# A change to a kernel

A Trainium2 kernel in Tile. Each change is traced through the code before it is run; then its result is given, and at the end why.

## The inputs

From the reference program:

~~~python
kernel_name = 'mk_gnn_ffn_d1_gnn_r8_ab3d14'
~~~

The reference program's inputs, by name, type and shape:

~~~text
x: float32 [12500, 256]
src: int32 [212500]
dst: int32 [212500]
L0_gnn_W: float32 [256, 256]
L0_gnn_att_src: float32 [4, 64]
L0_gnn_att_dst: float32 [4, 64]
L0_gnn_bias: float32 [256]
L0_gnn_ln_gamma: float32 [256]
L0_gnn_ln_beta: float32 [256]
L0_ffn_Wr: float32 [256, 8]
L0_ffn_br: float32 [8]
L0_ffn_W1: float32 [8, 256, 512]
L0_ffn_b1: float32 [8, 512]
L0_ffn_W2: float32 [8, 512, 256]
L0_ffn_b2: float32 [8, 256]
L0_ffn_gamma: float32 [256]
L0_ffn_beta: float32 [256]
~~~

## The kernel

This version passes the check below. Parts that the changes do not touch are left out, as marked.

~~~python
import math
from contextlib import ExitStack
import concourse.bass as bass
import concourse.tile as tile
from concourse import mybir
from concourse._compat import with_exitstack
from concourse.masks import make_identity
F32 = mybir.dt.float32
BF16 = mybir.dt.bfloat16
I32 = mybir.dt.int32
AF = mybir.ActivationFunctionType
ALU = mybir.AluOpType
AX = mybir.AxisListType
PSUM = bass.MemoryType.PSUM
DRAM = bass.MemoryType.DRAM
P = 128
GN = 4
GE = 4
AHEAD = 3
TE = 18
UE = 6
EPS = 1e-5
SLOPE = 0.2
TOP_K = 2
CAPACITY_FACTOR = 1.25
@with_exitstack
def gnn_ffn_kernel(ctx: ExitStack, tc: tile.TileContext, x, src, dst, W, att_src, att_dst, bias,
                   g_gamma, g_beta, Wr, br, W1, b1, W2, b2, f_gamma, f_beta, out):
    nc = tc.nc
    N, D = x.shape
    E = src.shape[0]
    H, C = att_src.shape
    HC = H * C
    NX, _, F = W1.shape
    KD = D // P
    KF = F // P
    KH = HC // P
    C1 = C + 1
    MW = H * C1
    TW = MW + H
    NT = -(-N // P)
    NA = (NT + 1) * P
    groups = [list(range(t, min(t + GN, NT))) for t in range(0, NT, GN)]
    def rows(t):
        return min(P, N - t * P)
    ctx.enter_context(tc.manual_schedule())
    keep = ctx.enter_context(tc.tile_pool(name="keep", bufs=1))
    dram = ctx.enter_context(tc.tile_pool(name="dram", bufs=1, space=DRAM))
    table = dram.tile([N, TW], F32, name="table")
    target = dram.tile([N, 2 * H], F32, name="target")
    x1 = dram.tile([N, D], F32, name="x1")
    acc = [dram.tile([NA, MW], F32, name=f"acc{i}") for i in range(2)]
    def node_rows(t2d, ts, w):
        full = [t for t in ts if rows(t) == P]
        got = []
        if full:
            a = t2d[full[0] * P:(full[-1] + 1) * P, 0:w]
            got.append((P, 0, len(full), a.rearrange("(c p) d -> p c d", p=P)))
        if len(full) < len(ts):
            t = ts[-1]
            a = t2d[t * P:t * P + rows(t), 0:w]
            got.append((rows(t), len(full), len(ts), a.rearrange("(c p) d -> p c d", c=1)))
        return got
    def spans(ts):
        full = [t for t in ts if rows(t) == P]
        got = [(P, 0, len(full))] if full else []
        if len(full) < len(ts):
            got.append((rows(ts[-1]), len(full), len(ts)))
        return got
    def across(v, n):
# ... lines 71 to 128 stand in the diff
    nc.gpsimd.iota(i_pj, pattern=[[1, P]], base=0, channel_multiplier=-1)
    i_p = keep.tile([P, 1], I32, name="i_p")
    nc.gpsimd.iota(i_p, pattern=[[1, 1]], base=0, channel_multiplier=1)
    pcol = keep.tile([P, 1], F32, name="pcol")
    nc.vector.tensor_copy(pcol, i_p)
    eps = keep.tile([P, 1], F32, name="eps")
    nc.vector.memset(eps, EPS)
    ones_c = keep.tile([P, 1], F32, name="ones_c")
    nc.vector.memset(ones_c, 1.0)
    ones_r = keep.tile([1, P], F32, name="ones_r")
    nc.vector.memset(ones_r, 1.0)
    def moments(pool, mv, ts, get):
        bn = pool.tile([P, GN, 6], F32, name="bn")
        for j, t in enumerate(ts):
            r = rows(t)
            nc.vector.bn_stats(bn[:r, j, :], get(j, r))
            nc.vector.bn_aggr(mv[:r, j, :], bn[:r, j, :])
    def inverse_std(pool, rstd, mv, ts):
        std = pool.tile([P, GN], F32, name="std")
        for r, c0, c1 in spans(ts):
            nc.scalar.activation(std[:r, c0:c1], mv[:r, c0:c1, 1], AF.Sqrt, bias=eps[:r])
            nc.vector.reciprocal(rstd[:r, c0:c1], std[:r, c0:c1])
# ... lines 151 to 229 stand in the diff
        a = [pool.tile([P, GN, MW], F32, name=f"a{i}") for i in range(2)]
        for a_s, a_d in zip(a, sources):
            if a_d is not None:
                for r, c0, c1, a_r in node_rows(a_d, ts, MW):
                    nc.sync.dma_start(a_s[:r, c0:c1, :], a_r)
        xc = pool.tile([P, GN, D + 1], F32, name="xc")
        for r, c0, c1, a_r in node_rows(x, ts, D):
            nc.sync.dma_start(xc[:r, c0:c1, :D], a_r)
        return a[0], a[1], xc
    def nodes(pool, pm, a0, xc, ts):
        t0 = ts[0]
        den = pool.tile([P, GN, H], F32, name="den")
        for r, c0, c1 in spans(ts):
            av = a0[:r, c0:c1, :].rearrange("p t (h c) -> p t h c", h=H)
            nc.vector.tensor_scalar(den[:r, c0:c1, :], av[:, :, :, C], 1e-16, None, op0=ALU.add)
            nc.vector.reciprocal(den[:r, c0:c1, :], den[:r, c0:c1, :])
        yield
        o = pool.tile([P, GN, D], F32, name="o")
        ob = pool.tile([P, GN, D], F32, name="ob")
        for r, c0, c1 in spans(ts):
            n = c1 - c0
            av = a0[:r, c0:c1, :].rearrange("p t (h c) -> p t h c", h=H)
            nc.vector.tensor_tensor(
                o[:r, c0:c1, :].rearrange("p t (h c) -> p t h c", h=H), av[:, :, :, :C],
                den[:r, c0:c1, :, None].to_broadcast([r, n, H, C]), ALU.mult)
            nc.vector.tensor_add(ob[:r, c0:c1, :], o[:r, c0:c1, :],
                                 vec["bias"][:r, None, :].to_broadcast([r, n, D]))
        yield
        mv = pool.tile([P, GN, 2], F32, name="mvc")
        moments(pool, mv, ts, lambda j, r: ob[:r, j, :])
        yield
        rstd = pool.tile([P, GN], F32, name="rstdc")
        off = pool.tile([P, GN], F32, name="offc")
        inverse_std(pool, rstd, mv, ts)
        for r, c0, c1 in spans(ts):
            nc.vector.scalar_tensor_tensor(off[:r, c0:c1], mv[:r, c0:c1, 0], -1.0,
                                           rstd[:r, c0:c1], op0=ALU.mult, op1=ALU.mult)
        for j, t in enumerate(ts):
            r = rows(t)
            nc.scalar.activation(o[:r, j, :], ob[:r, j, :], AF.Identity, bias=off[:r, j:j + 1],
                                 scale=rstd[:r, j:j + 1])
        yield
        for r, c0, c1 in spans(ts):
            n = c1 - c0
            nc.vector.tensor_mul(ob[:r, c0:c1, :], o[:r, c0:c1, :],
                                 vec["gg"][:r, None, :].to_broadcast([r, n, D]))
            nc.vector.tensor_add(o[:r, c0:c1, :], ob[:r, c0:c1, :],
                                 vec["gb"][:r, None, :].to_broadcast([r, n, D]))
        yield
        mv2 = pool.tile([P, GN, 2], F32, name="mv2")
        for r, c0, c1 in spans(ts):
            nc.vector.scalar_tensor_tensor(
                xc[:r, c0:c1, :D], o[:r, c0:c1, :], 0.0, xc[:r, c0:c1, :D],
                op0=ALU.max, op1=ALU.add)
        moments(pool, mv2, ts, lambda j, r: xc[:r, j, :D])
        yield
        rstd2 = pool.tile([P, GN], F32, name="rstd2")
        inverse_std(pool, rstd2, mv2, ts)
        for r, c0, c1 in spans(ts):
            nc.vector.tensor_copy(stat[:r, t0 + c0:t0 + c1, 0], mv2[:r, c0:c1, 0])
            nc.vector.tensor_copy(stat[:r, t0 + c0:t0 + c1, 1], rstd2[:r, c0:c1])
            nc.vector.tensor_copy(xc[:r, c0:c1, D], mv2[:r, c0:c1, 0])
        for j, t in enumerate(ts):
            r = rows(t)
            nc.tensor.matmul(pm, stat[:r, t, 1:2], xc[:r, j, :], start=(t == 0),
                             stop=(t == NT - 1))
        for r, c0, c1, a in node_rows(x1, ts, D):
            nc.sync.dma_start(a, xc[:r, c0:c1, :D])
    def token_mean(pool, pm):
        sm = pool.tile([1, D + 1], F32, name="sm")
        nc.vector.tensor_copy(sm, pm)
        nc.vector.tensor_scalar(mean, sm[:, :D], sm[:, D:], 1.0 / N, op0=ALU.subtract,
                                op1=ALU.mult)
    CT = TE * P
# ... lines 304 to 364 stand in the diff
            nc.gpsimd.indirect_dma_start(
# ... lines 366 to 382 stand in the diff
        units = [(t, k0) for t in range(NT) for k0 in range(0, TE, UE)]
        with tc.tile_pool(name="pw", bufs=2) as pw, \
                tc.tile_pool(name="pwg", bufs=AH + 2) as pwg, \
                tc.tile_pool(name="pcw", bufs=2) as pcw, \
                tc.tile_pool(name="psb", bufs=1, space=PSUM) as psb, \
                tc.tile_pool(name="psa2", bufs=2, space=PSUM) as psa2, \
                tc.tile_pool(name="psw", bufs=2, space=PSUM) as psw, \
                tc.tile_pool(name="psc", bufs=1, space=PSUM) as psc:
            pm = psc.tile([1, D + 1], F32, name="pm")
            got, ohT, oh, ad, ms, po, group = {}, {}, {}, {}, {}, {}, {}
            def gather(u):
                t, k0 = u
                got[u] = pwg.tile([P, UE, TW], F32, name="rows_w")
                for k in range(UE):
                    nc.gpsimd.indirect_dma_start(
                        out=got[u][:, k, :], out_offset=None, in_=table,
                        in_offset=bass.IndirectOffsetOnAxis(ap=src_c[:, k0 + k, t:t + 1], axis=0))
            def across_rows(u):
                t, k0 = u
                pb_ = psb.tile([P, UE * P], F32, name="pb_")
                for o in range(0, UE * P, 512):
                    n = min(512, UE * P - o)
                    nc.tensor.matmul(pb_[:, o:o + n], ident_b[:, t:t + 1].to_broadcast([P, P]),
                                     wrow_b[:, k0 * P + o:k0 * P + o + n], start=True, stop=True)
                ohT[u] = pw.tile([P, UE * P], BF16, name="ohT", bufs=3)
                nc.vector.tensor_scalar(ohT[u], pb_, pcol, None, op0=ALU.is_equal)
            def targets(u):
                t, k0 = u
                ad[u] = psa2.tile([P, UW + UE * H], F32, name="ad")
                for k in range(UE):
                    nc.tensor.matmul(ad[u][:, k * (6 * H + 1):(k + 1) * (6 * H + 1)],
                                     ohT[u][:, k * P:(k + 1) * P], t3_all[:, t, :],
                                     start=True, stop=True)
                del ohT[u]
            def weights(u):
                rs = got[u]
                av = ad[u][:, :UW].rearrange("p (k v) -> p k v", k=UE)
                adv = pw.tile([P, UE, 2 * H], F32, name="adv")
                nc.vector.tensor_reduce(
                    adv, av[:, :, :6 * H].rearrange("p k (s v) -> p k v s", s=3), AX.X, ALU.add)
                z = pw.tile([P, UE, H], F32, name="zw")
                nc.vector.tensor_add(z, rs[:, :, MW:], adv[:, :, :H])
                z2 = pw.tile([P, UE, H], F32, name="z2w")
                nc.vector.scalar_tensor_tensor(z2, z, SLOPE, z, op0=ALU.mult, op1=ALU.max)
                z3 = pw.tile([P, UE, H], F32, name="z3w")
                nc.vector.tensor_sub(z3, z2, adv[:, :, H:])
                nc.scalar.activation(
                    ad[u][:, UW:].rearrange("p (k h) -> p k h", h=H), z3, AF.Exp)
            def edge_rows(u):
                av = ad[u][:, :UW].rearrange("p (k v) -> p k v", k=UE)
                oh[u] = pw.tile([P, UE, P], F32, name="oh", bufs=3)
                nc.vector.tensor_tensor(oh[u], jrow[:, None, :].to_broadcast([P, UE, P]),
                                        av[:, :, 6 * H:].to_broadcast([P, UE, P]), ALU.is_equal)
            def messages(u):
                ms[u] = pw.tile([P, UE, MW], F32, name="ms", bufs=3)
                pe = ad.pop(u)[:, UW:].rearrange("p (k h) -> p k h", h=H)
                nc.vector.tensor_tensor(
                    ms[u].rearrange("p t (h c) -> p t h c", h=H),
                    got.pop(u)[:, :, :MW].rearrange("p t (h c) -> p t h c", h=H),
                    pe[:, :, :, None].to_broadcast([P, UE, H, C1]), ALU.mult)
            def sums(u):
                t, k0 = u
                if k0 == 0:
                    po[t] = psw.tile([P, MW], F32, name="po_w")
                m, e = ms.pop(u), oh.pop(u)
# ... lines 448 to 452 left out
                g, j, r = t // GN, t % GN, rows(t)
                a0, a1, _ = group[g]
                nc.vector.tensor_add(a0[:r, j, :], po.pop(t)[:r], a1[:r, j, :])
# ... lines 456 to 462 left out
            for n in range(U + 1):
                if n + AH < U:
                    gather(units[n + AH])
                if n < U:
                    t, k0 = units[n]
                    if k0 == 0 and t % GN == 0:
                        group[t // GN] = node_tiles(pcw, groups[t // GN], None, table)
# ... lines 470 to 477 left out
                if n:
                    t, k0 = units[n - 1]
                    sums(units[n - 1])
                    if k0 + UE >= TE and t == groups[t // GN][-1]:
                        a0, _, xc = group.pop(t // GN)
                        running.append(nodes(pcw, pm, a0, xc, groups[t // GN]))
                running = [g for g in running if next(g, running) is None]
            while running:
                running = [g for g in running if next(g, running) is None]
            token_mean(pcw, pm)
    def by_scatter():
        with tc.tile_pool(name="pb1", bufs=1) as pb1, tc.tile_pool(name="pbg", bufs=AHEAD + 2) as pbg, \
                tc.tile_pool(name="pb", bufs=2) as pb, \
                tc.tile_pool(name="pss", bufs=2, space=PSUM) as pss, \
                tc.tile_pool(name="pso", bufs=4, space=PSUM) as pso:
            for ts in groups:
                for r, c0, c1, a in node_rows(target, ts, 2 * H):
                    nc.scalar.dma_start(a, tg_all[:r, ts[0] + c0:ts[0] + c1, :])
            per = NA // P
            zero = pb1.tile([P, 9 * MW], F32, name="zero")
            nc.gpsimd.memset(zero, 0.0)
            acc1 = acc[1].rearrange("(p k) d -> p (k d)", p=P)
            for k in range(0, per, 9):
                n = min(9, per - k) * MW
                nc.scalar.dma_start(acc1[:, k * MW:k * MW + n], zero[:, :n])
            nc.scalar.dma_start(acc[0][N:N + P, :], zero[:, :MW])
            for ts in groups:
                tc0 = pb.tile([P, GN, MW], F32, name="tc0")
                for (r, c0, c1, a), (_, _, _, a_o) in zip(node_rows(table, ts, MW),
                                                          node_rows(acc[0], ts, MW)):
                    nc.scalar.dma_start(tc0[:r, c0:c1, :], a)
                    nc.scalar.dma_start(a_o, tc0[:r, c0:c1, :])
            before = pb1.tile([P, P], F32, name="before")
            nc.vector.tensor_scalar(before, i_pj, 0.0, None, op0=ALU.is_lt)
            spare = pb1.tile([P, 1], F32, name="spare")
            nc.vector.tensor_scalar(spare, pcol, float(N), None, op0=ALU.add)
            TM = E // P
            ET = E - TM * P
            TA = TM + (1 if ET else 0)
            src_i = pb1.tile([P, TA], I32, name="src_g")
            dst_i = pb1.tile([P, TA], I32, name="dst_g")
            for t_i, e in ((src_i, src), (dst_i, dst)):
                if TM:
                    nc.scalar.dma_start(t_i[:, :TM], e[0:TM * P].rearrange("(p t) -> p t", p=P))
                if ET:
                    nc.scalar.dma_start(t_i[:ET, TM:TA], e[TM * P:E].rearrange("(p t) -> p t", t=1))
            dst_f = pb1.tile([P, TA], F32, name="dst_f")
            to_spare = pb1.tile([P, TA], F32, name="to_spare")
            for r, c0, c1 in ((P, 0, TM), (ET, TM, TA)):
                if r and c1 > c0:
                    nc.vector.tensor_copy(dst_f[:r, c0:c1], dst_i[:r, c0:c1])
                    nc.vector.tensor_scalar(to_spare[:r, c0:c1], dst_f[:r, c0:c1], -1.0, spare[:r],
                                            op0=ALU.mult, op1=ALU.add)
            egroups = [(P, list(range(t, min(t + GE, TM)))) for t in range(0, TM, GE)]
# ... lines 532 to 534 left out
            def gather(g, k):
# ... lines 536 to 538 left out
                if k == 0:
                    got[g] = (pbg.tile([P, GE, TW], F32, name="rows_s"),
                              pbg.tile([P, GE, 2 * H], F32, name="rows_t"))
                for to, table_, idx in ((got[g][0], table, src_i), (got[g][1], target, dst_i)):
                    nc.gpsimd.indirect_dma_start(
                        out=to[:r, k, :], out_offset=None, in_=table_,
                        in_offset=bass.IndirectOffsetOnAxis(ap=idx[:r, ts[k]:ts[k] + 1], axis=0))
            eq, where = {}, {}
            def equal_targets(g):
                r, ts = egroups[g]
                n, t0 = len(ts), ts[0]
                ps = pss.tile([P, GE, P], F32, name="ps")
                for k, t in enumerate(ts):
                    nc.tensor.transpose(ps[:, k, :r], dst_f[:r, t:t + 1].to_broadcast([r, P]),
                                        ident[:r, :r])
                eq[g] = pb.tile([P, GE, P], F32, name="eq", bufs=3)
                nc.vector.tensor_tensor(eq[g][:r, :n, :r], ps[:r, :n, :r],
                                        dst_f[:r, t0:t0 + n, None].to_broadcast([r, n, r]),
                                        ALU.is_equal)
                eb = pb.tile([P, GE, P], F32, name="eb")
                nc.vector.tensor_tensor(eb[:r, :n, :r], eq[g][:r, :n, :r],
                                        before[:r, None, :r].to_broadcast([r, n, r]), ALU.mult)
                cnt = pb.tile([P, GE], F32, name="cnt")
                nc.vector.tensor_reduce(cnt[:r, :n], eb[:r, :n, :r], AX.X, ALU.add)
                off = pb.tile([P, GE], F32, name="off")
                nc.vector.scalar_tensor_tensor(off[:r, :n], cnt[:r, :n], 0.0,
                                               to_spare[:r, t0:t0 + n], op0=ALU.is_gt, op1=ALU.mult)
                where[g] = pb.tile([P, GE], I32, name="where", bufs=3)
                nc.vector.tensor_tensor(where[g][:r, :n], off[:r, :n], dst_f[:r, t0:t0 + n], ALU.add)
            sums = {}
            def messages(g):
                r, ts = egroups[g]
                n = len(ts)
                rs, rt = got.pop(g)
                z = pb.tile([P, GE, H], F32, name="ze")
                nc.vector.tensor_add(z[:r, :n], rs[:r, :n, MW:], rt[:r, :n, :H])
                z2 = pb.tile([P, GE, H], F32, name="z2")
                nc.vector.scalar_tensor_tensor(z2[:r, :n], z[:r, :n], SLOPE, z[:r, :n],
                                               op0=ALU.mult, op1=ALU.max)
# ... lines 578 to 581 left out
                ms = pb.tile([P, GE, MW], F32, name="ms")
                nc.vector.tensor_tensor(
                    ms[:r, :n].rearrange("p t (h c) -> p t h c", h=H),
                    rs[:r, :n, :MW].rearrange("p t (h c) -> p t h c", h=H),
                    pe[:r, :n, :, None].to_broadcast([r, n, H, C1]), ALU.mult)
                sums[g] = pb.tile([P, GE, MW], F32, name="sums", bufs=3)
                e = eq.pop(g)
                for k in range(n):
                    po = pso.tile([P, MW], F32, name="po")
                    nc.tensor.matmul(po[:r], e[:r, k, :r], ms[:r, k, :], start=True, stop=True)
                    nc.scalar.copy(sums[g][:r, k, :], po[:r])
            def scatter(g, k):
# ... lines 594 to 596 left out
                nc.gpsimd.indirect_dma_start(
                    out=acc[ts[k] % 2],
                    out_offset=bass.IndirectOffsetOnAxis(ap=where[g][:r, k:k + 1], axis=0),
                    in_=sums[g][:r, k, :], in_offset=None, compute_op=ALU.add)
# ... lines 601 to 604 left out
            for g in range(len(egroups)):
# ... lines 606 to 612 left out
                del sums[g], where[g]
        with tc.tile_pool(name="pgc", bufs=2) as pgc, \
                tc.tile_pool(name="psg", bufs=1, space=PSUM) as psc:
            pm = psc.tile([1, D + 1], F32, name="pm")
            for ts in groups:
                a0, a1, xc = node_tiles(pgc, ts, *acc)
                for r, c0, c1 in spans(ts):
                    nc.vector.tensor_add(a0[:r, c0:c1, :], a0[:r, c0:c1, :], a1[:r, c0:c1, :])
                for _ in nodes(pgc, pm, a0, xc, ts):
                    pass
            token_mean(pgc, pm)
    ordered = nc.values_load(in_order, min_val=0, max_val=1)
# ... lines 625 to 628 left out
    first.close()
    w1s = keep.tile([P, TOP_K, KD, F], F32, name="w1s")
# ... lines 631 to 633 left out
    with tc.tile_pool(name="pr", bufs=1) as pr, tc.tile_pool(name="psr", bufs=1, space=PSUM) as psr:
        def row(name, *shape):
            return pr.tile([1, *shape], F32, name=name)
        p_mean = psr.tile([P, KD], F32, name="p_mean")
        for d in range(KD):
            nc.tensor.matmul(p_mean[:, d:d + 1], mean[:, d * P:(d + 1) * P], ones_r[:, 0:1],
                             start=True, stop=True)
        mean_c = pr.tile([P, KD], F32, name="mean_c")
        nc.vector.tensor_copy(mean_c, p_mean)
        p_lg = psr.tile([1, NX], F32, name="p_lg")
        for d in range(KD):
            nc.tensor.matmul(p_lg, mean_c[:, d:d + 1], Wr_sb[:, d, :],
                             start=(d == 0), stop=(d == KD - 1))
        lg = row("lg", NX)
        nc.vector.tensor_add(lg, p_lg, br_sb)
        def softmax(v, name):
            mx, sh, ex, sm, rc, res = (row(f"{name}{i}", n) for i, n in enumerate((1, NX, NX, 1, 1, NX)))
            nc.vector.tensor_reduce(mx, v, AX.X, ALU.max)
            nc.vector.tensor_scalar(sh, v, mx, None, op0=ALU.subtract)
            nc.scalar.activation(ex, sh, AF.Exp)
            nc.vector.tensor_reduce(sm, ex, AX.X, ALU.add)
            nc.vector.reciprocal(rc, sm)
            nc.vector.tensor_scalar(res, ex, rc, None, op0=ALU.mult)
            return res
        rw = softmax(lg, "sa")
        capacity = float(math.ceil(N * CAPACITY_FACTOR / NX))
        load = row("load", NX)
        nc.vector.tensor_scalar(load, rw, float(N), 1e-30, op0=ALU.mult, op1=ALU.max)
        il = row("il", NX)
        nc.vector.reciprocal(il, load)
        sc = row("sc", NX)
        nc.vector.tensor_scalar(sc, il, capacity, 1.0, op0=ALU.mult, op1=ALU.min)
        rs = row("rs", NX)
        nc.vector.tensor_mul(rs, rw, sc)
        v = softmax(rs, "sb")
        i_ej = pr.tile([1, NX, NX], I32, name="i_ej")
        nc.gpsimd.iota(i_ej, pattern=[[-1, NX], [1, NX]], base=0, channel_multiplier=0)
        earlier = row("earlier", NX, NX)
        nc.vector.tensor_scalar(earlier, i_ej, 0.0, None, op0=ALU.is_lt)
        i_e = pr.tile([1, NX], I32, name="i_e")
        nc.gpsimd.iota(i_e, pattern=[[1, NX]], base=0, channel_multiplier=0)
        number = row("number", NX)
        nc.vector.tensor_copy(number, i_e)
        vj = v[:, None, :].to_broadcast([1, NX, NX])
        ve = v[:, :, None].to_broadcast([1, NX, NX])
        gt, same, tied, ahead = (row(n, NX, NX) for n in ("gt", "same", "tied", "ahead"))
        nc.vector.tensor_tensor(gt, vj, ve, ALU.is_gt)
        nc.vector.tensor_tensor(same, vj, ve, ALU.is_equal)
        nc.vector.tensor_mul(tied, same, earlier)
        nc.vector.tensor_add(ahead, gt, tied)
        rank = row("rank", NX)
        nc.vector.tensor_reduce(rank, ahead, AX.X, ALU.add)
        oh = row("oh", TOP_K + 1, NX)
        prod = row("prod", 2 * TOP_K, NX)
        for k in range(TOP_K):
            nc.vector.tensor_scalar(oh[:, k, :], rank, float(k), None, op0=ALU.is_equal)
            nc.vector.tensor_mul(prod[:, k, :], oh[:, k, :], number)
            nc.vector.tensor_mul(prod[:, TOP_K + k, :], oh[:, k, :], v)
        ew = row("ew", 2 * TOP_K)
        nc.vector.tensor_reduce(ew, prod, AX.X, ALU.add)
        df, ed, dn = row("df", 1), row("ed", 1), row("dn", 1)
        nc.vector.tensor_sub(df, ew[:, 3:4], ew[:, 2:3])
        nc.scalar.activation(ed, df, AF.Exp)
        nc.vector.tensor_scalar(dn, ed, 1.0, None, op0=ALU.add)
        nc.vector.reciprocal(ew[:, 2:3], dn)
        nc.vector.tensor_mul(ew[:, 3:4], ed, ew[:, 2:3])
        wd = row("wd", NX)
        nc.vector.tensor_scalar(wd, oh[:, 0, :], ew[:, 2:3], None, op0=ALU.mult)
        nc.vector.scalar_tensor_tensor(oh[:, 2, :], oh[:, 1, :], ew[:, 3:4], wd,
                                       op0=ALU.mult, op1=ALU.add)
# ... lines 704 to 707 left out
        for w_s, w_d, kn in ((w1s, W1, KD), (w2s, W2, KF)):
            flat = w_d.rearrange("e r c -> (e r) c")
            for k in range(TOP_K):
                at = pr.tile([P, 1], F32, name="at", bufs=2)
                nc.vector.scalar_tensor_tensor(at, ewc[:, k:k + 1], float(kn * P), pcol,
                                               op0=ALU.mult, op1=ALU.add)
                for c in range(kn):
                    ix = pr.tile([P, 1], I32, name="ix", bufs=4)
                    nc.vector.tensor_scalar(ix, at, float(c * P), None, op0=ALU.add)
                    nc.gpsimd.indirect_dma_start(
                        out=w_s[:, k, c, :], out_offset=None, in_=flat,
                        in_offset=bass.IndirectOffsetOnAxis(ap=ix, axis=0))
        for k in range(TOP_K):
            nc.vector.tensor_scalar(w2s[:, k], w2s[:, k], ewc[:, TOP_K + k:TOP_K + k + 1], None,
                                    op0=ALU.mult)
# ... lines 723 to 728 left out
        for c in range(KF):
            nc.tensor.matmul(p_b1[:, c, :], b1_sb[:, c * P:(c + 1) * P], ohc[:, :TOP_K],
# ... lines 731 to 733 left out
        nc.vector.tensor_copy(wdc, ohc[:, TOP_K:].to_broadcast([NX, P]))
        p_b2 = psr.tile([P, D], F32, name="p_b2")
        nc.tensor.matmul(p_b2, wdc, b2_sb, start=True, stop=True)
        nc.vector.tensor_copy(b2w, p_b2)
    with tc.tile_pool(name="pd", bufs=2) as pd, \
            tc.tile_pool(name="pst", bufs=2, space=PSUM) as pst, \
            tc.tile_pool(name="psh", bufs=3, space=PSUM) as psh, \
            tc.tile_pool(name="psy", bufs=2, space=PSUM) as psy:
        ready = {}
        def tokens(i):
            ts = groups[i]
            if i + 2 < len(groups):
                xg[i + 2] = load_rows(pd, "xd", x1, groups[i + 2], 4)
            xd = xg[i]
            xf = pd.tile([P, GN, D], F32, name="xf")
            for j, t in enumerate(ts):
                r = rows(t)
                nc.vector.tensor_scalar(xf[:r, j, :], xd[:r, j, :], stat[:r, t, 0:1],
                                        stat[:r, t, 1:2], op0=ALU.subtract, op1=ALU.mult)
            xT = pd.tile([P, KD, GN * P], F32, name="xfT")
            for d in range(KD):
                pT = pst.tile([P, GN * P], F32, name="pTd")
                n = 0
                for j, t in enumerate(ts):
                    r = rows(t)
                    nc.tensor.transpose(pT[:, n:n + r], xf[:r, j, d * P:(d + 1) * P], ident[:r, :r])
                    n += r
                nc.vector.tensor_copy(xT[:, d, :n], pT[:, :n])
            xb = pd.tile([P, GN, D], F32, name="xb")
            for r, c0, c1 in spans(ts):
# ... lines 764 to 766 left out
        xg = {i: load_rows(pd, "xd", x1, ts, 4) for i, ts in enumerate(groups[:2])}
        tokens(0)
        for i, ts in enumerate(groups):
            xd = xg.pop(i)
            xT, xb, n = ready.pop(i)
            hT = pd.tile([P, TOP_K * KF, GN * P], F32, name="hT")
            for k in range(TOP_K):
                for c in range(KF):
                    ph = psh.tile([P, GN * P], F32, name="phd")
# ... lines 776 to 785 left out
                py = psy.tile([P, D], F32, name="py")
# ... lines 787 to 790 left out
            mv = pd.tile([P, GN, 2], F32, name="mvd")
            rstd = pd.tile([P, GN], F32, name="rstdd")
# ... lines 793 to 829 left out
~~~

## The check

Each version is built for the chip and then run in the instruction-level simulator with its race detector on. The run must end, and the outputs must be finite and agree with the reference within bounds. A version can fail by a data race, a semaphore race, a deadlock, NaN or inf, wrong values, a read of memory that it has not written, or a refusal by the build. The simulator fills memory that was never written with NaN and refuses most reads of bytes that still belong to an earlier tile. Tile gives a tile its slot at its first write; tiles of one tag take their slots in the order in which the code first writes them, while other ready work may be reordered; a deadlock over slots is found when the kernel is built.

## Change 1, to the kernel above

~~~diff
--- before.py
+++ after.py
@@ -71,58 +71,60 @@
         return bass.AP(tensor=v.tensor, offset=v.offset, ap=[[0, P], [1, n]])
     first = ExitStack()
     once = first.enter_context(tc.tile_pool(name="once", bufs=1))
-    W_sb = once.tile([P, KD, HC], F32, name="W_sb")
-    nc.sync.dma_start(W_sb, W.rearrange("(k p) f -> p k f", p=P))
+    early = ExitStack()
+    pa1 = early.enter_context(tc.tile_pool(name="pa1", bufs=1))
+    W_sb = pa1.tile([P, KD, HC], F32, name="W_sb")
+    nc.scalar.dma_start(W_sb, W.rearrange("(k p) f -> p k f", p=P))
+    att_c = pa1.tile([P, 2, KH], F32, name="att_c")
+    for s, att in enumerate((att_src, att_dst)):
+        with nc.allow_non_contiguous_dma(reason="one value of each row"):
+            nc.scalar.dma_start(att_c[:, s, :], bass.AP(tensor=att.tensor, offset=att.offset,
+                                                        ap=[[1, P], [P, KH]]))
     def load_rows(pool, name, of, ts, bufs):
         got = pool.tile([P, GN, D], F32, name=name, bufs=bufs)
         for r, c0, c1, a in node_rows(of, ts, D):
             nc.sync.dma_start(got[:r, c0:c1, :], a)
         return got
-    attbd = once.tile([P, KH, 2 * H], F32, name="attbd")
-    nc.vector.memset(attbd, 0.0)
-    for s, att in enumerate((att_src, att_dst)):
-        for h in range(H):
-            k, r = divmod(h * C, P)
-            nc.scalar.dma_start(attbd[r:r + C, k, s * H + h:s * H + h + 1],
-                                att[h, :].rearrange("(c o) -> c o", o=1))
+    pa = early.enter_context(tc.tile_pool(name="pa", bufs=3))
+    xg = {i: load_rows(pa, "xa", x, ts, 5) for i, ts in enumerate(groups[:4])}
     CE = -(-E // P)
     CE += -CE % 16
     NC_ = -(-E // CE)
     last_n = E - (NC_ - 1) * CE
     FAR = 2 * N + 2 * P
-    drow_i = once.tile([P, CE], I32, name="drow_i")
+    drow_i = pa1.tile([P, CE], I32, name="drow_i")
     nc.gpsimd.memset(drow_i, FAR)
     at = 0
     while at < NC_ - 1:
         n = NC_ - 1 - at
         n = n - n % 16 if n > 16 else n
-        nc.scalar.dma_start(drow_i[at:at + n, :],
-                            dst[at * CE:(at + n) * CE].rearrange("(p t) -> p t", p=n))
+        nc.sync.dma_start(drow_i[at:at + n, :],
+                          dst[at * CE:(at + n) * CE].rearrange("(p t) -> p t", p=n))
         at += n
-    nc.scalar.dma_start(drow_i[at:at + 1, :last_n],
-                        dst[at * CE:E].rearrange("(p t) -> p t", p=1))
-    ends_i = once.tile([P, 4], I32, name="ends_i")
+    nc.sync.dma_start(drow_i[at:at + 1, :last_n],
+                      dst[at * CE:E].rearrange("(p t) -> p t", p=1))
+    ends_i = pa1.tile([P, 4], I32, name="ends_i")
     nc.gpsimd.memset(ends_i, FAR)
     nc.gpsimd.memset(ends_i[:, 1:2], 0)
     with nc.allow_non_contiguous_dma(reason="one target of each row"):
         for col, at, row0, n in ((0, 0, 0, NC_), (1, CE - 1, 0, NC_ - 1), (1, E - 1, NC_ - 1, 1),
                                  (2, CE, 0, NC_ - 1), (3, CE - 1, 0, NC_ - 1)):
             if n:
-                nc.scalar.dma_start(ends_i[row0:row0 + n, col:col + 1],
-                                    bass.AP(tensor=dst.tensor, offset=dst.offset + at,
-                                            ap=[[CE, n], [1, 1]]))
+                nc.sync.dma_start(ends_i[row0:row0 + n, col:col + 1],
+                                  bass.AP(tensor=dst.tensor, offset=dst.offset + at,
+                                          ap=[[CE, n], [1, 1]]))
     vec = {}
     for name, v in (("bias", bias), ("gg", g_gamma), ("gb", g_beta), ("fg", f_gamma), ("fb", f_beta)):
         vec[name] = keep.tile([P, D], F32, name=f"v_{name}")
-        nc.scalar.dma_start(vec[name], across(v, D))
+        nc.sync.dma_start(vec[name], across(v, D))
     Wr_sb = keep.tile([P, KD, NX], F32, name="Wr_sb")
-    nc.scalar.dma_start(Wr_sb, Wr.rearrange("(k p) e -> p k e", p=P))
+    nc.sync.dma_start(Wr_sb, Wr.rearrange("(k p) e -> p k e", p=P))
     br_sb = keep.tile([1, NX], F32, name="br_sb")
-    nc.scalar.dma_start(br_sb, br.rearrange("(o e) -> o e", o=1))
+    nc.sync.dma_start(br_sb, br.rearrange("(o e) -> o e", o=1))
     b1_sb = keep.tile([NX, F], F32, name="b1_sb")
-    nc.scalar.dma_start(b1_sb, b1)
+    nc.sync.dma_start(b1_sb, b1)
     b2_sb = keep.tile([NX, D], F32, name="b2_sb")
-    nc.scalar.dma_start(b2_sb, b2)
+    nc.sync.dma_start(b2_sb, b2)
     ident = keep.tile([P, P], F32, name="ident")
     make_identity(nc, ident)
     i_pj = once.tile([P, P], I32, name="i_pj")
@@ -151,79 +153,144 @@
     def norm_stats(pool, mv, rstd, ts, get):
         moments(pool, mv, ts, get)
         inverse_std(pool, rstd, mv, ts)
+    ad_all = pa1.tile([P, NT, 2 * H], F32, name="ad_all")
+    nc.gpsimd.memset(ad_all[:, NT - 1, :], 0.0)
     tg_all = once.tile([P, NT, 2 * H], F32, name="tg_all")
     t3_all = once.tile([P, NT, 6 * H + 1], BF16, name="t3_all")
-    nc.gpsimd.memset(t3_all, 0.0)
     prow = once.tile([P, 1], F32, name="prow")
     nc.vector.tensor_scalar(prow, pcol, 1.0, None, op0=ALU.add)
-    nc.vector.tensor_copy(t3_all[:, :, 6 * H], prow.to_broadcast([P, NT]))
-    with tc.tile_pool(name="pa", bufs=3) as pa, tc.tile_pool(name="pa1", bufs=1) as pa1, \
-            tc.tile_pool(name="psa", bufs=2, space=PSUM) as psa:
-        WT = pa1.tile([P, KH, D], F32, name="WT")
+    psa = early.enter_context(tc.tile_pool(name="psa", bufs=2, space=PSUM))
+    attbd = pa1.tile([P, KH, 2 * H], F32, name="attbd")
+    nc.vector.memset(attbd, 0.0)
+    for h in range(H):
+        k, r = divmod(h * C, P)
+        nc.vector.tensor_copy(attbd[r:r + C, k, h:2 * H:H], att_c[r:r + C, :, k])
+    WT = pa1.tile([P, KH, D], F32, name="WT")
+    for k in range(KH):
+        pw = psa.tile([P, 2, D], F32, name="pT")
+        for d in range(KD):
+            nc.tensor.transpose(pw[:, 0, d * P:(d + 1) * P], W_sb[:, d, k * P:(k + 1) * P], ident)
+        nc.vector.tensor_copy(WT[:, k, :], pw[:, 0, :])
+    WE = pa1.tile([P, KD, HC + 2 * H], F32, name="WE")
+    nc.vector.tensor_copy(WE[:, :, :HC], W_sb)
+    for d in range(KD):
+        pw = psa.tile([P, 2, D], F32, name="pT")
         for k in range(KH):
-            pw = psa.tile([P, D], F32, name="pT")
+            nc.tensor.matmul(pw[:, 0, :2 * H], WT[:, k, d * P:(d + 1) * P], attbd[:, k, :],
+                             start=(k == 0), stop=(k == KH - 1))
+        nc.vector.tensor_copy(WE[:, d, HC:], pw[:, 0, :2 * H])
+    pairs = [list(range(t, min(t + 2, NT))) for t in range(0, NT, 2)]
+    PG = GN // 2
+    tbs, xns, xTs, stats = {}, {}, {}, {}
+    def row_stats(q):
+        if q >= len(pairs):
+            return
+        g, ts = q // PG, groups[q // PG]
+        if q % PG == 0:
+            if g not in xg:
+                xg[g] = load_rows(pa, "xa", x, ts, 5)
+            stats[g] = (pa.tile([P, GN, 2], F32, name="mv"), pa.tile([P, GN], F32, name="rstd"),
+                        pa.tile([P, GN, 6], F32, name="bn"))
+        mv, rstd, bn = stats[g]
+        for t in pairs[q]:
+            r, j = rows(t), t % GN
+            nc.vector.bn_stats(bn[:r, j, :], xg[g][:r, j, :])
+            nc.vector.bn_aggr(mv[:r, j, :], bn[:r, j, :])
+        if pairs[q][-1] == ts[-1]:
+            inverse_std(pa, rstd, mv, ts)
+    def normed(q):
+        if q >= len(pairs):
+            return
+        g = q // PG
+        mv, rstd, _ = stats[g]
+        xns[q] = pa.tile([P, 2, D], F32, name="xn")
+        for i, t in enumerate(pairs[q]):
+            r, j = rows(t), t % GN
+            nc.vector.tensor_scalar(xns[q][:r, i, :], xg[g][:r, j, :], mv[:r, j, 0:1],
+                                    rstd[:r, j:j + 1], op0=ALU.subtract, op1=ALU.mult)
+        if pairs[q][-1] == groups[g][-1]:
+            del stats[g], xg[g]
+            if g + 4 < len(groups):
+                xg[g + 4] = load_rows(pa, "xa", x, groups[g + 4], 5)
+    def transposed(q):
+        if q >= len(pairs):
+            return
+        pT = psa.tile([P, 2, D], F32, name="pT")
+        xn = xns.pop(q)
+        for i, t in enumerate(pairs[q]):
+            r = rows(t)
             for d in range(KD):
-                nc.tensor.transpose(pw[:, d * P:(d + 1) * P], W_sb[:, d, k * P:(k + 1) * P], ident)
-            nc.vector.tensor_copy(WT[:, k, :], pw)
-        WE = pa1.tile([P, KD, HC + 2 * H], F32, name="WE")
-        nc.vector.tensor_copy(WE[:, :, :HC], W_sb)
-        for d in range(KD):
-            pw = psa.tile([P, 2 * H], F32, name="pw")
-            for k in range(KH):
-                nc.tensor.matmul(pw, WT[:, k, d * P:(d + 1) * P], attbd[:, k, :],
-                                 start=(k == 0), stop=(k == KH - 1))
-            nc.vector.tensor_copy(WE[:, d, HC:], pw)
-        xg = {i: load_rows(pa, "xa", x, ts, 4) for i, ts in enumerate(groups[:3])}
-        for i, ts in enumerate(groups):
-            if i + 3 < len(groups):
-                xg[i + 3] = load_rows(pa, "xa", x, groups[i + 3], 4)
-            xa = xg.pop(i)
-            mv = pa.tile([P, GN, 2], F32, name="mv")
-            rstd = pa.tile([P, GN], F32, name="rstd")
-            norm_stats(pa, mv, rstd, ts, lambda j, r: xa[:r, j, :])
-            tb = pa.tile([P, GN, TW], F32, name="tb")
-            ad = pa.tile([P, GN, 2 * H], F32, name="ad")
-            tg = tg_all[:, ts[0]:ts[-1] + 1, :]
-            t3 = t3_all[:, ts[0]:ts[-1] + 1, :6 * H]
-            z = pa.tile([P, GN, H], F32, name="z")
-            for j, t in enumerate(ts):
-                r = rows(t)
-                xn = pa.tile([P, D], F32, name="xn")
-                nc.vector.tensor_scalar(xn[:r], xa[:r, j, :], mv[:r, j, 0:1], rstd[:r, j:j + 1],
-                                        op0=ALU.subtract, op1=ALU.mult)
-                pT = psa.tile([P, D], F32, name="pT")
-                for d in range(KD):
-                    nc.tensor.transpose(pT[:, d * P:d * P + r], xn[:r, d * P:(d + 1) * P],
-                                        ident[:r, :r])
-                xT = pa.tile([P, KD, P], F32, name="xT")
-                nc.scalar.copy(xT[:, :, :r], pT.rearrange("p (d q) -> p d q", d=KD)[:, :, :r])
-                ph = psa.tile([P, HC + 2 * H], F32, name="ph")
-                for d in range(KD):
-                    nc.tensor.matmul(ph[:r], xT[:, d, :r], WE[:, d, :],
-                                     start=(d == 0), stop=(d == KD - 1))
-                nc.scalar.copy(
-                    tb[:r, j, :MW].rearrange("p (h c) -> p h c", h=H)[:, :, :C],
-                    ph[:r, :HC].rearrange("p (h c) -> p h c", h=H))
-                nc.vector.tensor_copy(ad[:r, j, :], ph[:r, HC:])
+                nc.tensor.transpose(pT[:, i, d * P:d * P + r], xn[:r, i, d * P:(d + 1) * P],
+                                    ident[:r, :r])
+        xTs[q] = pa.tile([P, 2, KD, P], F32, name="xT")
+        pv = pT.rearrange("p i (d q) -> p i d q", d=KD)
+        for r, c0, c1 in spans(pairs[q]):
+            nc.scalar.copy(xTs[q][:, c0:c1, :, :r], pv[:, c0:c1, :, :r])
+    def products(q):
+        g, ts = q // PG, groups[q // PG]
+        if q % PG == 0:
+            tbs[g] = pa.tile([P, GN, TW], F32, name="tb")
+        tb = tbs[g]
+        ph = psa.tile([P, 2, 512], F32, name="ph")
+        xT = xTs.pop(q)
+        for i, t in enumerate(pairs[q]):
+            r = rows(t)
+            for d in range(KD):
+                nc.tensor.matmul(ph[:r, i, :HC + 2 * H], xT[:, i, d, :r], WE[:, d, :],
+                                 start=(d == 0), stop=(d == KD - 1))
+        t0 = pairs[q][0]
+        j0 = t0 % GN
+        for r, c0, c1 in spans(pairs[q]):
+            nc.scalar.copy(
+                tb[:r, j0 + c0:j0 + c1, :MW].rearrange("p t (h c) -> p t h c", h=H)[:, :, :, :C],
+                ph[:r, c0:c1, :HC].rearrange("p t (h c) -> p t h c", h=H))
+            nc.scalar.copy(ad_all[:r, t0 + c0:t0 + c1, :], ph[:r, c0:c1, HC:HC + 2 * H])
+        if pairs[q][-1] == ts[-1]:
             for r, c0, c1 in spans(ts):
-                g = (slice(None, r), slice(c0, c1))
                 nc.gpsimd.memset(
                     tb[:r, c0:c1, :MW].rearrange("p t (h c) -> p t h c", h=H)[:, :, :, C], 1.0)
-                nc.vector.tensor_copy(tb[g + (slice(MW, TW),)], ad[g + (slice(0, H),)])
-                nc.vector.tensor_copy(tg[g + (slice(0, H),)], ad[g + (slice(H, 2 * H),)])
-                nc.vector.tensor_add(z[g], ad[g + (slice(0, H),)], ad[g + (slice(H, 2 * H),)])
-                nc.vector.scalar_tensor_tensor(tg[g + (slice(H, 2 * H),)], z[g], SLOPE, z[g],
-                                               op0=ALU.mult, op1=ALU.max)
-                left = tg
-                for i in range(3):
-                    part = slice(2 * H * i, 2 * H * (i + 1))
-                    nc.vector.tensor_copy(t3[g + (part,)], left[g])
-                    if i < 2:
-                        rest = pa.tile([P, GN, 2 * H], F32, name=f"rest{i}")
-                        nc.vector.tensor_sub(rest[g], left[g], t3[g + (part,)])
-                        left = rest
+                nc.gpsimd.tensor_copy(tb[:r, c0:c1, MW:],
+                                      ad_all[:r, ts[0] + c0:ts[0] + c1, :H])
             for r, c0, c1, a in node_rows(table, ts, TW):
                 nc.sync.dma_start(a, tb[:r, c0:c1, :])
+            del tbs[g]
+    def target_values(t0, t1):
+        n = t1 - t0
+        tg = tg_all[:, t0:t1, :]
+        z = pa.tile([P, n, H], F32, name="z", bufs=1)
+        nc.vector.tensor_copy(tg[:, :, :H], ad_all[:, t0:t1, H:])
+        nc.vector.tensor_add(z, ad_all[:, t0:t1, :H], ad_all[:, t0:t1, H:])
+        nc.vector.scalar_tensor_tensor(tg[:, :, H:], z, SLOPE, z, op0=ALU.mult, op1=ALU.max)
+        left = tg
+        for i in range(3):
+            part = t3_all[:, t0:t1, 2 * H * i:2 * H * (i + 1)]
+            nc.vector.tensor_copy(part, left)
+            if i < 2:
+                rest = pa.tile([P, n, 2 * H], F32, name=f"rest{i}", bufs=1)
+                nc.vector.tensor_sub(rest, left, part)
+                left = rest
+    def tables(others):
+        steps = len(pairs)
+        row_stats(0)
+        row_stats(1)
+        normed(0)
+        row_stats(2)
+        normed(1)
+        transposed(0)
+        done = 0
+        for q in range(steps):
+            row_stats(q + 3)
+            normed(q + 2)
+            transposed(q + 1)
+            products(q)
+            next(others, None)
+            at = pairs[q][0]
+            if at - done >= NT // 3 and steps - q > 4:
+                target_values(done, at)
+                done = at
+        for _ in others:
+            pass
+        target_values(done, NT)
     stat = keep.tile([P, NT, 2], F32, name="stat")
     mean = keep.tile([1, D], F32, name="mean")
     def node_tiles(pool, ts, *sources):
@@ -304,61 +371,54 @@
     src_c = once.tile([P, TE, NT], I32, name="src_c")
     wrow_b = once.tile([P, CT], BF16, name="wrow_b")
     ident_b = once.tile([P, P], BF16, name="ident_b")
-    nc.vector.tensor_copy(ident_b, ident)
     jrow = once.tile([P, P], F32, name="jrow")
     in_order = once.tile([1, 1], I32, name="in_order")
-    with tc.tile_pool(name="pq", bufs=1) as pq, tc.tile_pool(name="psq", bufs=1, space=PSUM) as psq:
+    pq = early.enter_context(tc.tile_pool(name="pq", bufs=1))
+    psq = early.enter_context(tc.tile_pool(name="psq", bufs=1, space=PSUM))
+    def stretches():
+        p_few = psq.tile([P, NT + 8], F32, name="p_few")
+        nc.vector.tensor_copy(ident_b, ident)
         nc.vector.tensor_scalar(jrow, i_pj, prow, None, op0=ALU.add)
+        yield
         first_of = pq.tile([P, NT], I32, name="first_of")
         nc.gpsimd.iota(first_of, pattern=[[P, NT]], base=0, channel_multiplier=0)
         first_f = pq.tile([P, NT], F32, name="first_f")
         nc.vector.tensor_copy(first_f, first_of)
+        yield
         tcol = pq.tile([P, 1], F32, name="tcol")
         nc.vector.tensor_scalar(tcol, pcol, float(P), None, op0=ALU.mult)
+        yield
         drow = pq.tile([P, CE], F32, name="drow")
         nc.vector.tensor_copy(drow, drow_i)
+        yield
         ends = pq.tile([P, 4], F32, name="ends")
         nc.vector.tensor_copy(ends, ends_i)
         under = pq.tile([P, NT], F32, name="under")
         nc.vector.tensor_scalar(under, first_f, ends[:, 0:1], None, op0=ALU.is_lt)
+        yield
         bound = pq.tile([P, 1], F32, name="bound")
         nc.vector.tensor_reduce(bound, under, AX.X, ALU.add)
         nc.vector.tensor_scalar(bound, bound, float(P), None, op0=ALU.mult)
+        yield
         less = pq.tile([P, CE], F32, name="less")
         nc.vector.tensor_scalar(less, drow, bound, None, op0=ALU.is_lt)
+        yield
         n_less = pq.tile([P, 1], F32, name="n_less")
         nc.vector.tensor_reduce(n_less, less, AX.X, ALU.add)
+        yield
         here = pq.tile([P, NT], F32, name="here")
         nc.vector.tensor_scalar(here, first_f, bound, n_less, op0=ALU.is_equal, op1=ALU.mult)
+        yield
         past = pq.tile([P, NT], F32, name="past")
         nc.vector.tensor_scalar(past, first_f, ends[:, 3:4], None, op0=ALU.is_gt)
         nc.vector.scalar_tensor_tensor(here, past, float(CE), here, op0=ALU.mult, op1=ALU.max)
-        p_start = psq.tile([1, NT], F32, name="p_start")
+        yield
+        p_start, p_startc, p_bad = p_few[:1, :NT], p_few[:, NT:NT + 1], p_few[:1, NT + 1:NT + 4]
         nc.tensor.matmul(p_start, ones_c, here, start=True, stop=True)
-        p_startc = psq.tile([P, 1], F32, name="p_startc")
         nc.tensor.matmul(p_startc[:NT], here, ones_c, start=True, stop=True)
+        yield
         start_i = pq.tile([P, 1], I32, name="start_i")
         nc.vector.tensor_scalar(start_i[:NT], p_startc[:NT], float(E - CT), None, op0=ALU.min)
-        bad = pq.tile([P, 3], F32, name="bad")
-        reach = pq.tile([P, 1], F32, name="reach")
-        nc.vector.tensor_sub(reach, ends[:, 1:2], bound)
-        nc.vector.tensor_scalar(bad[:, 0:1], reach, float(P), None, op0=ALU.is_ge)
-        nc.vector.tensor_tensor(bad[:, 1:2], ends[:, 2:3], ends[:, 1:2], ALU.is_lt)
-        down = pq.tile([P, CE], F32, name="down")
-        nc.vector.tensor_tensor(down[:, 1:], drow[:, 1:], drow[:, :CE - 1], ALU.is_lt)
-        nc.vector.tensor_reduce(bad[:, 2:3], down[:, 1:], AX.X, ALU.add)
-        starts = pq.tile([1, NT + 1], F32, name="starts")
-        nc.vector.memset(starts, float(E))
-        nc.vector.tensor_copy(starts[:, :NT], p_start)
-        many = pq.tile([1, NT + 3], F32, name="many")
-        nc.vector.tensor_sub(many[:, :NT], starts[:, 1:], starts[:, :NT])
-        nc.vector.tensor_scalar(many[:, :NT], many[:, :NT], float(CT), None, op0=ALU.is_gt)
-        p_bad = psq.tile([1, 3], F32, name="p_bad")
-        nc.tensor.matmul(p_bad, ones_c, bad, start=True, stop=True)
-        nc.vector.tensor_copy(many[:, NT:], p_bad)
-        n_bad = pq.tile([1, 1], F32, name="n_bad")
-        nc.vector.tensor_reduce(n_bad, many, AX.X, ALU.add)
-        nc.vector.tensor_scalar(in_order, n_bad, 0.0, None, op0=ALU.is_equal)
         drow2 = pq.tile([P, CT], I32, name="drow2")
         srow2 = pq.tile([P, CT], I32, name="srow2")
         for t_i, e in ((drow2, dst), (srow2, src)):
@@ -366,17 +426,51 @@
                 out=t_i[:NT, :], out_offset=None,
                 in_=bass.AP(tensor=e.tensor, offset=e.offset, ap=[[1, E], [1, 1]]),
                 in_offset=bass.IndirectOffsetOnAxis(ap=start_i[:NT, :], axis=0))
+        yield
+        bad = pq.tile([P, 3], F32, name="bad")
+        reach = pq.tile([P, 1], F32, name="reach")
+        nc.vector.tensor_sub(reach, ends[:, 1:2], bound)
+        nc.vector.tensor_scalar(bad[:, 0:1], reach, float(P), None, op0=ALU.is_ge)
+        yield
+        nc.vector.tensor_tensor(bad[:, 1:2], ends[:, 2:3], ends[:, 1:2], ALU.is_lt)
+        yield
+        down = pq.tile([P, CE], F32, name="down")
+        nc.vector.tensor_tensor(down[:, 1:], drow[:, 1:], drow[:, :CE - 1], ALU.is_lt)
+        yield
+        nc.vector.tensor_reduce(bad[:, 2:3], down[:, 1:], AX.X, ALU.add)
+        yield
+        starts = pq.tile([1, NT + 1], F32, name="starts")
+        nc.vector.memset(starts, float(E))
+        nc.vector.tensor_copy(starts[:, :NT], p_start)
+        yield
+        many = pq.tile([1, NT + 3], F32, name="many")
+        nc.vector.tensor_sub(many[:, :NT], starts[:, 1:], starts[:, :NT])
+        nc.vector.tensor_scalar(many[:, :NT], many[:, :NT], float(CT), None, op0=ALU.is_gt)
+        yield
+        nc.tensor.matmul(p_bad, ones_c, bad, start=True, stop=True)
+        yield
+        nc.vector.tensor_copy(many[:, NT:], p_bad)
+        yield
+        n_bad = pq.tile([1, 1], F32, name="n_bad")
+        nc.vector.tensor_reduce(n_bad, many, AX.X, ALU.add)
+        nc.vector.tensor_scalar(in_order, n_bad, 0.0, None, op0=ALU.is_equal)
+        yield
         nc.gpsimd.memset(wrow_b, 0.0)
+        yield
         nc.vector.tensor_scalar(wrow_b[:NT], drow2[:NT], tcol[:NT], None, op0=ALU.subtract)
         srow = pq.tile([P, CT], F32, name="srow")
-        nc.scalar.copy(srow[:NT], srow2[:NT])
+        nc.gpsimd.tensor_copy(srow[:NT], srow2[:NT])
+        yield
         for k0 in range(0, TE, 4):
             n = min(4, TE - k0)
-            p_t = psq.tile([P, 4, P], F32, name="p_t", bufs=2)
+            p_t = psq.tile([P, 4, P], F32, name="p_t")
             for k in range(n):
                 nc.tensor.transpose(p_t[:, k, :NT], srow[:NT, (k0 + k) * P:(k0 + k + 1) * P],
                                     ident[:NT, :NT])
+            yield
             nc.vector.tensor_copy(src_c[:, k0:k0 + n, :], p_t[:, :n, :NT])
+    tables(stretches())
+    early.close()
     def by_tiles():
         AH = 4
         UW = UE * (6 * H + 1)
~~~

### Trace

1. The diff, hunk by hunk.
   - Hunk 1 moves `W_sb` and `drow_i`/`ends_i` to pool `pa1`, adds `att_c`, opens `pa` early, and prefetches four groups of `xa` with `bufs=5`. It also swaps the issuing queues between `nc.scalar` and `nc.sync`.
   - Hunk 2 adds `ad_all`, deletes a memset and a copy on `t3_all`, and builds `attbd` by vector copies. It replaces the table loop by `row_stats`, `normed`, `transposed`, `products` and `target_values`. PSUM tags are now `pT` [P,2,D] and `ph` [P,2,512].
   - Hunks 3 and 4 turn the stretch code into a generator `stretches()`, with PSUM tags `p_few` and `p_t`, and move `ident_b` and the `srow` copy.
   - Hunk 4 runs `tables(stretches())`, then `early.close()`.

2. Does `attbd` receive the right elements? `att_c[p, s, k]` holds flat element `p + P*k`, from `ap=[[1, P], [P, KH]]`. Head h starts at `k, r = divmod(h * C, P)`, so its element c is flat `k*128 + r + c`, which is partition r+c, column k. The destination `h:2 * H:H` names columns h and H+h, the same places as the old `s * H + h`. Source and destination have the same partitions. The memset precedes the copies on the same engine, and Tile adds the waits. The mapping holds.

3. Do the `xa` slots circulate? Groups 0 to 3 take four of five slots. `row_stats(0)`, `row_stats(1)`, `normed(0)`, `row_stats(2)`, `normed(1)` follow. `normed(1)` ends group 0, deletes `xg[0]` and loads group 4 into the fifth slot. `normed(3)`, reached in trip q=1, loads group 5 into the slot of group 0, whose last reader was already issued. No tile's first write waits for a later reader. Middle trips repeat this, and past the end the guard `if q >= len(pairs)` returns.

4. Is the statistic ready before its use? `inverse_std` runs at the group's last pair. For q=0 the loop has `row_stats(3)` and then `normed(2)`, so group 1 (pairs 2 and 3) has its `rstd` first. For q=1, `row_stats(4)` precedes `normed(3)`, which uses group 1's finished `rstd`. An odd final pair is itself last, so its `inverse_std` runs at once. The order is sound. The other dictionaries are popped once per pair, with `xn`, `xT`, `tb` and the statistics all at three slots.

5. PSUM. `ph` is 2*512*4 = 4096 bytes, two banks, times two bufs = 4 banks. Each product writes `ph[:r, i, :HC + 2 * H]`, inside bank i. `pT` is 2*D*4 bytes; with D at most 256 it is one bank, times two = 2. `p_few` and `p_t` add one each, so the total is 8 of 8. The input list gives `x` as [12500, 256], so D = 256, and this exact filling is consistent with it. The pools close before `by_tiles` opens its own.

6. `p_few` holds `p_start`, `p_startc` and `p_bad`, all in one bank. Each is a single matmul with `start=True, stop=True`. The Trainium skill's page on PSUM says that such a start clears written-bits in the bank and quadrants, not data. None of the three is an accumulation left open, so their values survive. The vector reads at the same bank are ordered against tensor writes by Tile. Nothing is lost here.

7. New operands. `nc.gpsimd.tensor_copy(tb..., ad_all...)` and `nc.gpsimd.tensor_copy(srow[:NT], srow2[:NT])` touch SBUF alone. `nc.scalar.copy(ad_all..., ph...)` reads PSUM and writes SBUF, which ScalarE may do. Legal.

8. Who writes `ad_all` in the partial last tile? `products` writes `:r` rows, and `nc.gpsimd.memset(ad_all[:, NT - 1, :], 0.0)` covers all rows of that tile beforehand. `target_values` reads all 128 partitions over `t0:t1`. Every earlier tile is full. So `tg_all` and the three split parts are written on every row, and the calls cover 0..done and done..NT with no gap. This is what the removed zero of `t3_all` served for columns 0 to 6H-1.

9. What of column 6H of `t3_all`? The shape is `[P, NT, 6 * H + 1]`. The removed lines are `nc.gpsimd.memset(t3_all, 0.0)` and `nc.vector.tensor_copy(t3_all[:, :, 6 * H], prow.to_broadcast([P, NT]))`. The new writer is `part = t3_all[:, t0:t1, 2 * H * i:2 * H * (i + 1)]` for i = 0, 1, 2. The parts are 0..2H-1, 2H..4H-1 and 4H..6H-1, so the last index written is 6H-1.

10. Is column 6H written elsewhere in the new text? `prow` is still computed, but its only remaining printed reader is `nc.vector.tensor_scalar(jrow, i_pj, prow, None, op0=ALU.add)`. In `stretches()` the writes go to `ident_b`, `jrow`, `src_c`, `wrow_b`, `in_order` and `pq` tiles; none names `t3_all`. Some lines of `by_tiles` are left out, but they are unchanged, and the passing version wrote this column before them.

11. Who reads it? `targets(u)` issues `nc.tensor.matmul(ad[u][:, k * (6 * H + 1):(k + 1) * (6 * H + 1)], ohT[u][:, k * P:(k + 1) * P], t3_all[:, t, :], ...)`. The moving operand includes column 6H on all 128 partitions. On the first unit, (0, 0), k=0, it reads `t3_all[:, 0, 6H]`, bytes with no write. `once` is opened before `early` and closed after, so these bytes are `t3_all`'s own, never filled. The product lands in `av[:, :, 6 * H:]`.

12. Consequence further on: `edge_rows` compares `jrow` with that value. Each edge should find its row number plus 1; with NaN no equality holds, so `oh` would be all zero and the sums would miss every edge. The bad read comes before this.

13. Does the path run? `ordered = nc.values_load(in_order, ...)` chooses between the two ways. The input draw is not printed; `by_scatter` uses `tg_all` and never `t3_all`. The whole `by_tiles` design presumes sorted targets, so that path is the likely one.

14. Weighing. The rotation, PSUM use, attention layout and last-tile rows hold. The lost write of column 6H is certain on any schedule that takes `by_tiles`. The first event expected is the matmul's read of memory never written. NaN or wrong sums would be its later signs. Forecast: failure by an unwritten read.

Verdict before the run: it reads memory that it has not written, or goes out of bounds (chance of passing: 4 in 100).

### Result

The version read memory that it had not written, or went out of bounds.

~~~text
RuntimeError: Attempt to read data for sbuf tensor t3_all_140 (id: 32) accessed memory that's partially uninitialized
~~~

## Why change 1 failed

Another version passed the same check. Against the failing version:

~~~diff
--- before.py
+++ after.py
@@ -159,6 +159,7 @@
     t3_all = once.tile([P, NT, 6 * H + 1], BF16, name="t3_all")
     prow = once.tile([P, 1], F32, name="prow")
     nc.vector.tensor_scalar(prow, pcol, 1.0, None, op0=ALU.add)
+    nc.gpsimd.tensor_copy(t3_all[:, :, 6 * H], prow.to_broadcast([P, NT]))
     psa = early.enter_context(tc.tile_pool(name="psa", bufs=2, space=PSUM))
     attbd = pa1.tile([P, KH, 2 * H], F32, name="attbd")
     nc.vector.memset(attbd, 0.0)
~~~

The message names `t3_all`, shaped `[P, NT, 6 * H + 1]`, and calls it partially uninitialized. The change deleted both early writers: `nc.gpsimd.memset(t3_all, 0.0)` and `nc.vector.tensor_copy(t3_all[:, :, 6 * H], prow.to_broadcast([P, NT]))`. The remaining writer, `part = t3_all[:, t0:t1, 2 * H * i:2 * H * (i + 1)]` with i from 0 to 2, ends at column 6H-1. Column 6H is left unwritten in every tile.

The reader is likely the matmul in `targets`, whose operand `t3_all[:, t, :]` takes all 6H+1 columns; the message does not name the instruction. The deciding rule, no read of unwritten memory, comes from the check and the message.

The repair line `nc.gpsimd.tensor_copy(t3_all[:, :, 6 * H], prow.to_broadcast([P, NT]))` fills that column with p+1 in SBUF. It is a cure, because it restores the value and not merely some filler. The zero fill need not return: `ad_all[:, NT - 1, :]` is zeroed, so `target_values` writes the other columns on all rows.

A chip would be harmed too (not run). `edge_rows` compares `jrow`, which holds j+1, with the selected value of this column. Leftover bytes there would place edges on wrong rows or on none.

The trace in hindsight. The forecast was right, by the true cause. Steps 9 to 11 decided it: the three parts end at 6H-1, while `targets` reads column 6H.

Step 4 is false in "popped once per pair", where its list includes `tb` and the statistics: `del tbs[g]` and `del stats[g], xg[g]` run once per group. Step 10 is false in saying the writes of `stretches()` go only to the tiles it lists: PSUM tiles `p_few` and `p_t` are written too. Neither alters the finding.

Step 13 guessed the branch, as the inputs and the branching lines are not printed. The message settles that a read of `t3_all` ran. The repaired version's pass settles that the PSUM pools fit.

To carry over. When a whole-tile fill and a separate column write are removed from a tile with an extra last column, list the column ranges of the remaining writers and compare them with the full-width read.
